# A change to a kernel

A Trainium2 kernel in raw Bass. Each change is traced through the code before it is run; then its result is given, and at the end why.

## The inputs

The reference program's inputs, by name, type and shape:

~~~text
x: float32 [4, 512, 512]
cond_2048: float32 [4, 512]
L0_attn_wq: float32 [512, 512]
L0_attn_wk: float32 [128, 512]
L0_attn_wv: float32 [128, 512]
L0_attn_wo: float32 [512, 512]
L0_cond2_W_ih: float32 [512, 1536]
L0_cond2_W_hh: float32 [512, 1536]
L0_cond2_b_ih: float32 [1536]
L0_cond2_b_hh: float32 [1536]
L0_ffn_gate_w: float32 [16, 512]
L0_ffn_w1: bfloat16 [16, 352, 512]
L0_ffn_w2: bfloat16 [16, 512, 352]
L0_ffn_w3: bfloat16 [16, 352, 512]
L0_ffn_sw1: bfloat16 [704, 512]
L0_ffn_sw2: bfloat16 [512, 704]
L0_ffn_sw3: bfloat16 [704, 512]
~~~

## The kernel

This version passes the check below. Parts that the changes do not touch are left out, as marked.

~~~python
from contextlib import ExitStack
import concourse.bass as bass
from concourse import mybir
P = 128
B, S, D = 4, 512, 512
NKV, G, HD = 8, 4, 16
E, TOPI, SI = 16, 352, 704
KT = D // P
ST = S // P
QT = NKV * G // 4
M3 = 3 * D // P
TB = 64
NBLK = S // TB
TOK = B * TB
SCH = -(-SI // P)
NCH = SCH + E * TOPI // P
NWG = (NCH - SCH) // 2
# ... lines 18 to 20 left out
QS = 2.0 ** -4
CREDIT = 1
COLS, HALFC = 32, 16
GIS = 4
HIDS, W2S = 10, 12
UP, DOWN = 8, 4
# ... lines 27 to 32 left out
def build(nc, a):
    with ExitStack() as ctx:
        def keep(name, shape, dt):
            return ctx.enter_context(nc.sbuf_tensor(name, shape, dt))
        ps = ctx.enter_context(nc.psum_tensor("ps", [P, 8, 512], F32))
        x2T = keep("x2T", [P, KT, B, S], F32)
        whh = keep("whh", [P, 2, KT, 3 * D], F16)
        wih = keep("wih", [P, 2, M3, KT, P], F16)
        bias = keep("bias", [P, 2, M3], F32)
# ... lines 42 to 47 left out
def attention(nc, a, ps, x2T, whh, wih, bias, spare, h):
    with ExitStack() as ctx:
        def sb(name, shape, dt):
            return ctx.enter_context(nc.sbuf_tensor(name, shape, dt))
        def sem(name):
            return ctx.enter_context(nc.semaphore(name))
        stage = sb("stage", [P, M3 * D], F32)
# ... lines 55 to 58 left out
        sums = sb("sums", [P, 8], F32)
        wsc = sb("wsc", [P, 4], F32)
        cs = sb("cs", [P, 2], F32)
        ones = sb("ones", [P, P], F32)
# ... lines 63 to 65 left out
        cst = sb("cst", [P, 8], F32)
# ... lines 67 to 71 left out
        qd = sb("qd", [P, 2, S], F16)
        share = sb("share", [P, ST * 4], F32)
        qq = sb("qq", [P, 2, QT, S], F16)
        va = sb("va", [P, 2, ST, NKV, 2 * HD], F32)
        mx = sb("mx", [P, ST, QT * 4], F32)
        nm = sb("nm", [P, ST, 4, QT * 4], F16)
        nmT = sb("nmT", [P, S], F16)
        ident = sb("ident", [P, P], F16)
        pairW = spare[:, 0:4 * S].bitcast(F16).rearrange("p (w k s) -> p w k s", w=2, k=KT)
        pairX = spare[:, 4 * S:8 * S].bitcast(F16).rearrange("p (w k s) -> p w k s", w=2, k=KT)
        gi0 = spare[:, 0:M3 * B * TB].rearrange("p (m b t) -> p m b t", m=M3, b=B)
        x2s = pairU[:].rearrange("p w k s -> p (w k s)")[:, 0:2 * KT * B * TB].rearrange("p (w k b t) -> p w k b t", w=2, k=KT, b=B)
        turned_out = dist[:, 0].rearrange("p (i r) -> p i r", r=32)
        scaled = dist[:, 1, 0:S // 2].rearrange("p (i r) -> p i r", r=HD)
        halves = dist[:, 2, 0:S // 2].bitcast(F16).rearrange("p (i w r) -> p i w r", w=2, r=HD)
        parts = stage[:, 4 * S:].rearrange("p (n s) -> p n s", n=8)
# ... lines 88 to 101 stand in the diff
        u_done, u_hi, u_lo = sem("u_done"), sem("u_hi"), sem("u_lo")
# ... lines 103 to 109 stand in the diff
        o_done, x2_done, x2s_hi, x2s_lo = sem("o_done"), sem("x2_done"), sem("x2s_hi"), sem("x2s_lo")
# ... lines 111 to 118 stand in the diff
                eng.wait_ge(sem, count)
# ... lines 120 to 125 stand in the diff
        def _(sp):
            def load_grid(b):
                need(sp, hat_abs, b * KT)
                sp.dma_start(grid[:], a["cond"][b:b + 1].to_broadcast([P, D])).then_inc(grid_in, 16)
            def load_x(b):
                sp.dma_start(x2T[:, :, b, :], a["xT"][b].rearrange("(k p) s -> p k s", p=P)).then_inc(x_in[b], 16)
            load_grid(0)
            sp.dma_start(cst[:], a["cst"]).then_inc(cst_in, 16)
            load_x(0)
            sp.dma_start(st_wk, a["wk"].rearrange("p k n -> p (k n)")).then_inc(wk_in, 16)
            sp.dma_start(st_wv, a["wv"].rearrange("p k n -> p (k n)")).then_inc(wv_in, 16)
            sp.dma_start(st_wq, a["wq"].rearrange("p k n -> p (k n)")).then_inc(wq_in, 16)
            for dst, src in ((negR, a["negR"]), (maskR, a["maskR"]), (sel, a["sel"]), (ident, a["ident"]), (bias, a["bias"])):
                sp.dma_start(dst[:], src).then_inc(const_in, 16)
            load_x(1)
# ... lines 141 to 160 stand in the diff
            nc.gpsimd.memset(ones[:], 1.0).then_inc(ones_set, 1)
            nc.gpsimd.memset(va[:], 1.0).then_inc(ones_set, 1)
            def next_grid(b):
                pool.wait_ge(grid_in, 16 * (b + 1))
                nc.gpsimd.tensor_scalar(grid[:], grid[:], 1.0, 0.5, ALU.add, ALU.mult).then_inc(grid_step, 1)
                pool.wait_ge(grid_step, 2 * b + 1)
                nc.gpsimd.tensor_scalar(grid[:], grid[:], float(D - 1), 0.0, ALU.mult, ALU.max).then_inc(grid_step, 1)
                pool.wait_ge(grid_step, 2 * b + 2)
                nc.gpsimd.tensor_scalar(grid[:], grid[:], float(D - 1), None, ALU.min).then_inc(grid_done, 1)
            def hat_low(b):
                pool.wait_ge(hat_hi, b + 1)
                nc.gpsimd.tensor_tensor(pairW[:, 1], dist[:], pairW[:, 0], ALU.subtract).then_inc(hat_lo, 1)
# ... lines 173 to 184 stand in the diff
                    nc.gpsimd.tensor_tensor(pairU[:, 1, n], parts[:, n], pairU[:, 0, n], ALU.subtract).then_inc(u_lo, 1)
            def x2(b):
                for n in range(KT):
                    pool.wait_ge(o_cp, b * KT + n + 1)
                    nc.gpsimd.tensor_tensor(x2T[:, n, b, :], parts[:, 4 + n], x2T[:, n, b, :], ALU.add).then_inc(x2_done, 1)
            def k_low(b):
# ... lines 191 to 221 stand in the diff
                        nc.gpsimd.tensor_tensor(x2s[:, 1, k, 0:B - 1], x2T[:, k, 0:B - 1, 0:TB], x2s[:, 0, k, 0:B - 1],
                                                ALU.subtract).then_inc(x2s_lo, 1)
        @block.scalar
        def _(act):
            def x_high(b):
                act.wait_ge(x_in[b], 16)
                need(act, u_done, b * KT)
                nc.scalar.copy(pairX[:, 0], x2T[:, :, b, :]).then_inc(x_hi, 1)
            def hat_part(b, k):
                act.wait_ge(grid_done, b + 1)
                need(act, hat_lo, b)
                need(act, on_split, (b - 2) * QT)
                nc.scalar.activation(dist[:, k], grid[:], ACT.Abs, bias=cst[:, k:k + 1]).then_inc(hat_abs, 1)
            def hat_end(b):
                act.wait_ge(hat_abs, (b + 1) * KT)
                nc.scalar.activation(dist[:], dist[:], ACT.Relu, bias=1.0, scale=-1.0).then_inc(hat_done, 1)
            def hat_high(b):
                act.wait_ge(hat_done, b + 1)
                need(act, u_done, b * KT)
                nc.scalar.copy(pairW[:, 0], dist[:]).then_inc(hat_hi, 1)
            def sign(dst, src, arrived):
                act.wait_ge(arrived, 16)
                nc.scalar.activation(dst, src, ACT.Sign).then_inc(signed, 1)
            def u_high(b):
                for n in range(KT):
                    act.wait_ge(u_done, b * KT + n + 1)
                    nc.scalar.copy(pairU[:, 0, n], ps[:, 6 + n % 2, :]).then_inc(u_hi, 1)
# ... lines 249 to 256 left out
            def u_parts(b):
                for n in range(KT):
                    act.wait_ge(u_done, b * KT + n + 1)
                    nc.scalar.copy(pairU[:, 0, n], ps[:, 6 + n % 2, :]).then_inc(u_hi, 1)
                    nc.scalar.copy(parts[:, n], ps[:, 6 + n % 2, :]).then_inc(u_cp, 1)
            def o_parts(b):
                for n in range(KT):
                    if b >= 0:
                        act.wait_ge(o_done, b * KT + n + 1)
                        act.wait_ge(cs_ready, 1)
                        nc.scalar.activation(parts[:, 4 + n], ps[:, 6 + n % 2, :], ACT.Identity, scale=cs[:, 1:2]).then_inc(o_cp, 1)
                    next_hat(b + 3, n)
            def kv_parts(b):
                for n in range(2):
                    act.wait_ge(k_done, b * 2 + n + 1)
                    act.wait_ge(u_lo, b * KT + n + 1)
                    nc.scalar.activation(kq[:, b % 2, 0, n], ps[:, 6 + n, :], ACT.Copy, scale=QS).then_inc(k_hi, 1)
                    nc.scalar.activation(parts[:, n], ps[:, 6 + n, :], ACT.Copy, scale=QS).then_inc(k_cp, 1)
                    next_hat(b + 1, KT + n)
                for n in range(2):
# ... lines 277 to 290 stand in the diff
                    nc.scalar.activation(kq[:, b % 2, 0, n], ps[:, 6 + n, :], ACT.Copy, scale=QS).then_inc(k_hi, 1)
                for n in range(2):
                    act.wait_ge(v_done, b * 2 + n + 1)
                    nc.scalar.copy(va[:, b % 2, 2 * n:2 * n + 2, :, 0:HD],
                                   ps[:, 6 + n, 0:2 * P].rearrange("p (t k d) -> p t k d", t=2, k=NKV)).then_inc(v_out, 1)
            def q_twice(b):
# ... lines 297 to 305 stand in the diff
                                         ACT.Identity, bias=bias[:, 0, m:m + 1]).then_inc(gi_done, 1)
            act.wait_ge(ones_set, 1)
            nc.scalar.activation(sums[:, 7:8], ones[:, 0:1], ACT.Abs).then_inc(primed, 1)
            act.wait_ge(cst_in, 16)
            for k in range(KT):
                hat_part(0, k)
            hat_end(0)
            hat_high(0)
# ... lines 314 to 369 stand in the diff
            def link(ins):
                steps[0] += 1
                ins.then_inc(dve_step, 1)
                dve.wait_ge(dve_step, steps[0])
            def u_low(b, n):
                dve.wait_ge(u_done, b * KT + n + 1)
                dve.wait_ge(u_hi, b * KT + n + 1)
                nc.vector.tensor_tensor(pairU[:, 1, n], ps[:, 6 + n % 2, :], pairU[:, 0, n], ALU.subtract).then_inc(u_lo, 1)
            def x2(b, n):
                dve.wait_ge(o_done, b * KT + n + 1)
                nc.vector.scalar_tensor_tensor(out=x2T[:, n, b, :], in0=ps[:, 6 + n % 2, :], scalar=cs[:, 1:2],
                                               in1=x2T[:, n, b, :], op0=ALU.mult, op1=ALU.add).then_inc(x2_done, 1)
            def k_low(b, n):
                dve.wait_ge(k_done, b * 2 + n + 1)
                dve.wait_ge(k_hi, b * 2 + n + 1)
# ... lines 385 to 394 stand in the diff
            def scales():
                dve.wait_ge(total, 1)
                link(nc.vector.tensor_reduce(wsc[:, 3:4], ps[:, 6, 3:7], AX.X, ALU.add))
                link(nc.vector.tensor_scalar(wsc[:, 3:4], wsc[:, 3:4], 1.0 / (2 * D * D), 1e-5, ALU.mult, ALU.max))
                for n, count in enumerate((2 * D * D, 2 * P * D, P * D)):
                    link(nc.vector.tensor_scalar(wsc[:, n:n + 1], ps[:, 6, n:n + 1], 1.0 / count, 1e-5, ALU.mult, ALU.max))
                link(nc.vector.tensor_tensor(cs[:, 0:1], wsc[:, 0:1], wsc[:, 1:2], ALU.mult))
                link(nc.vector.tensor_scalar(cs[:, 0:1], cs[:, 0:1], HD ** -0.5 / (QS * QS), None, ALU.mult))
                link(nc.vector.tensor_tensor(cs[:, 1:2], wsc[:, 2:3], wsc[:, 3:4], ALU.mult))
                dve.sem_inc(cs_ready, 1)
            dve.wait_ge(grid_in, 16)
            link(nc.vector.tensor_scalar(grid[:], grid[:], 1.0, 0.5, ALU.add, ALU.mult))
            link(nc.vector.tensor_scalar(grid[:], grid[:], float(D - 1), 0.0, ALU.mult, ALU.max))
            nc.vector.tensor_scalar(grid[:], grid[:], float(D - 1), None, ALU.min).then_inc(grid_done, 1)
# ... lines 409 to 412 left out
            nc.vector.tensor_tensor(pairX[:, 1], x2T[:, :, 0, :], pairX[:, 0], ALU.subtract).then_inc(x_lo, 1)
            dve.wait_ge(hat_hi, 1)
            nc.vector.tensor_tensor(pairW[:, 1], dist[:], pairW[:, 0], ALU.subtract).then_inc(hat_lo, 1)
            weigh(st_wk, sums[:, 1:2], wk_in)
            weigh(st_wv, sums[:, 2:3], wv_in)
            for n in range(KT):
                u_low(0, n)
                if n == 1:
                    weigh(st_wq, sums[:, 0:1], wq_in)
            for n in range(2):
                k_low(0, n)
# ... lines 424 to 430 stand in the diff
                for i in range(NP):
                    g, half = divmod(i, 2)
                    tile, st = divmod(g, ST)
                    h0 = 4 * tile + 2 * half
# ... lines 435 to 440 stand in the diff
                dve.wait_ge(nm_turned, b + 1)
                nc.vector.tensor_copy(nmT[:], ps[:, 6, 0:S // 2].bitcast(F16)).then_inc(nmT_done, 1)
                if b + 2 < B:
# ... lines 444 to 452 stand in the diff
                    link(nc.vector.tensor_copy(halves[:, :, 0], scaled))
                    link(nc.vector.tensor_tensor(halves[:, :, 1], scaled, halves[:, :, 0], ALU.subtract))
                    nc.vector.transpose(pairO[:, t].rearrange("p (i r) -> p i r", r=32),
                                        halves.rearrange("p i w r -> p i (w r)")).then_inc(on_split, 1)
            for n in range(KT):
                x2(B - 1, n)
            dve.wait_ge(x2s_hi, 2)
            nc.vector.tensor_tensor(x2s[:, 1, :, B - 1], x2T[:, :, B - 1, 0:TB], x2s[:, 0, :, B - 1], ALU.subtract).then_inc(x2s_lo, 1)
        @block.tensor
# ... lines 462 to 474 stand in the diff
                    out = claim(x2_done if b == B - 1 else o_cp, b * KT + n + 1)
                    for t in range(QT):
                        mm = pe.matmul(out, sgo[:, t, n * P:(n + 1) * P], pairO[:, t], start=(t == 0), stop=(t == QT - 1),
                                       skip_group_check=True)
                        if t == QT - 1:
                            mm.then_inc(o_done, 1)
                        yield
            def interpolate(b):
                pe.wait_ge(x_lo, b + 1)
                pe.wait_ge(hat_lo, b + 1)
                for n in range(KT):
                    out = claim(u_cp, (b - 1) * KT + n + 1) if b else claim(u_lo, n + 1)
                    for k in range(KT):
                        for w in range(2):
                            for x in range(2):
                                mm = pe.matmul(out, pairW[:, w, k, n * P:(n + 1) * P], pairX[:, x, k],
                                               start=(k + w + x == 0), stop=(k == KT - 1 and w + x == 2), skip_group_check=True)
# ... lines 492 to 501 stand in the diff
                        for u in range(2):
                            mm = pe.matmul(out, sgk[:, k, n], pairU[:, u, k], start=(k + u == 0), stop=(k == KT - 1 and u == 1),
                                           skip_group_check=True)
                            if k == KT - 1 and u == 1:
                                mm.then_inc(k_done, 1)
                            yield
                for n in range(2):
                    out = claim(v_out, b * 2 + n + 1)
                    for t in range(2):
                        at = (2 * n + t) * P
                        for k in range(KT):
                            for u in range(2):
                                mm = pe.matmul(out[:, t * P:(t + 1) * P], pairU[:, u, k, at:at + P], sgv[:, k],
                                               start=(t + k + u == 0), stop=(k == KT - 1 and u == 1), skip_group_check=True)
# ... lines 516 to 523 stand in the diff
                                           skip_group_check=True)
# ... lines 525 to 537 stand in the diff
                                mm = pe.matmul(out[:, 0:(last - first) * TB], wih[:, w, m, k], x2s[:, x, k, first:last].rearrange("p b t -> p (b t)"),
                                               start=(k + w + x == 0), stop=(k == KT - 1 and w + x == 2), skip_group_check=True)
                                if k == KT - 1 and w + x == 2:
                                    mm.then_inc(g_done, 1)
                                yield
            def beside_scores(b):
                if b + 1 < B:
# ... lines 545 to 557 stand in the diff
                for kk in range(2):
                    for j in range(4):
                        r = slice(32 * j, 32 * j + 32)
                        pe.matmul(ps[:, bank_of(n, j), 0:(st + 1) * P], qq[r, b % 2, tile, at], kq[r, b % 2, kk, tile % 2, 0:(st + 1) * P],
                                  start=(kk == 0), stop=False, skip_group_check=True)
                for c in range(4):
                    for j in range(4):
                        r = slice(32 * j, 32 * j + 32)
                        mm = pe.matmul(ps[:, bank_of(n, j), st * P + 32 * c:(st + 1) * P], negR[r, c], maskR[r, 0, c, 32 * c:P],
                                       start=False, stop=(c == 3), skip_group_check=True)
                        if c == 3 and j % 2:
                            mm.then_inc(s_full, 1)
            def weights_turned(b, g):
                tile, tt = divmod(g, ST)
# ... lines 572 to 575 left out
                for kk in range(2):
                    for j in range(4):
                        r = slice(32 * j, 32 * j + 32)
                        pe.matmul(ps[:, bank_of(n, j), tt * P:S], kq[r, b % 2, kk, tile % 2, at], qq[r, b % 2, tile, tt * P:S],
                                  start=(kk == 0), stop=False, skip_group_check=True)
                for j in range(4):
                    r = slice(32 * j, 32 * j + 32)
                    pe.matmul(ps[:, bank_of(n, j), tt * P:S], sel[r, tile], nmT[r, tt * P:S], start=False, stop=False,
                              skip_group_check=True)
                for c in range(4):
                    for j in range(4):
                        r = slice(32 * j, 32 * j + 32)
                        mm = pe.matmul(ps[:, bank_of(n, j), tt * P:tt * P + 32 * c + 32], negR[r, c], maskR[r, 1, c, 0:32 * c + 32],
                                       start=False, stop=(c == 3), skip_group_check=True)
                        if c == 3 and j % 2:
                            mm.then_inc(s_full, 1)
# ... lines 592 to 628 stand in the diff
                    mm = pe.transpose(ps[:, 6, st * 64:(st + 1) * 64].bitcast(F16), nm[:, st].rearrange("p j h -> p (j h)"), ident[:])
                mm.then_inc(nm_turned, 1)
                pe.wait_ge(nmT_done, b + 1)
                for g in range(NG):
# ... lines 633 to 644 stand in the diff
        def sb(name, shape, dt):
            return ctx.enter_context(nc.sbuf_tensor(name, shape, dt))
        def sem(name):
            return ctx.enter_context(nc.semaphore(name))
        gi1 = sb("gi1", [P, M3, B, TB], F32)
        gi = (spare[:, 0:M3 * B * TB].rearrange("p (m b t) -> p m b t", m=M3, b=B), gi1[:])
# ... lines 651 to 687 left out
        first = sb("first", [P, 2], F32)
# ... lines 689 to 691 left out
        xs_hi, xs_lo, g_done, g_out = sem("xs_hi"), sem("xs_lo"), sem("g_done2"), sem("g_out")
# ... lines 693 to 708 left out
        RB, ZB, NB, WB, YB = 0, 1, 2, 4, 5
        UB = (3, 7)
# ... lines 711 to 713 left out
        def need(eng, sem, count):
            if count > 0:
                eng.wait_ge(sem, count)
# ... lines 717 to 725 left out
        TURN, RESULT, EXPERTS = 7, 9, 10
# ... lines 727 to 732 left out
        LATE = sum(LEFT)
        def gated(i):
            return sum(1 for at in GATE if at <= i)
        UPS = [3, 10, 16, 22, 29, 34, 40, 46, 53, 60]
        DOWNS = [0] * EXPERTS
        for i in range(EXPERTS, TB):
# ... lines 739 to 741 left out
            total = UP * NCH - UPS[EXPERTS - 1] + DOWN * NCH - LATE + NWG - 1
# ... lines 743 to 751 left out
        def _(sp):
            for dst, src in ((gwf[:], a["gate"]), (ne[:], a["ne"]), (identf[:], a["identf"]), (owner[:], a["owner"])):
                sp.dma_start(dst, src).then_inc(init_in, 16)
            def send_gates(j):
                sp.wait_ge(g_out, j + 1)
                sp.dma_start(gi_dram[1 + j // M3, :, j % M3], gis[:, j % GIS].rearrange("p b t -> p (b t)")).then_inc(gi_sent[j % GIS], 16)
# ... lines 758 to 784 left out
        def _(pool):
# ... lines 786 to 849 left out
        def _(act):
# ... lines 851 to 856 left out
            def gates_out(j):
                act.wait_ge(g_done, j + 1)
                m = j % M3
                if j < M3:
                    out = gi1[:, m]
                else:
                    need(act, gi_sent[j % GIS], (j - M3) // GIS * 16)
                    out = gis[:, j % GIS]
                nc.scalar.activation(out, ps[:, YB + j % 2, 0:TOK].rearrange("p (b t) -> p b t", b=B), ACT.Identity,
                                     bias=bias[:, 0, m:m + 1]).then_inc(g_out, 1)
# ... lines 867 to 943 left out
        def _(dve):
# ... lines 945 to 1077 left out
        def _(pe):
            def scan_step(g):
                pe.wait_ge(h_ready, g + 1)
                for gate, (bank, done) in enumerate(((RB, r_done), (ZB, z_done), (NB, n_done))):
                    for k in range(KT):
                        for s in range(2):
                            for j in range(P // COLS):
                                at = gate * D + j * P
                                mm = pe.matmul(ps[j * COLS:(j + 1) * COLS, bank, 0:P], hcur[:, k], whh[:, s, k, at:at + P],
                                               start=(k + s == 0), stop=(k == KT - 1 and s == 1), skip_group_check=True)
                    mm.then_inc(done, 1)
            def later_gates():
                for j in range(GATES):
                    q, m = divmod(j, M3)
                    need(pe, g_out, j - 1)
                    for k in range(KT):
                        pe.wait_ge(xs_lo, q * KT + k + 1)
                        for w in range(2):
                            for x in range(2):
                                mm = pe.matmul(ps[:, YB + j % 2, 0:TOK], wih[:, w, m, k], xs[:, q % 2, x, k].rearrange("p b t -> p (b t)"),
# ... lines 1098 to 1101 left out
            def weigh(f, p):
# ... lines 1103 to 1106 left out
                for c in range(2):
                    mm = pe.matmul(ps[:, WB, c * TOK:(c + 1) * TOK], owner[:, 2 * p + c], dwT[:],
                                   start=(c == 0), stop=True, skip_group_check=True)
                mm.then_inc(weighed, 1)
            def up(f, c):
# ... lines 1112 to 1114 left out
                for w in range(2):
                    for k in range(KT):
                        for s in range(2):
                            mm = pe.matmul(ps[:, UB[u], w * TOK:(w + 1) * TOK], w13[:, u, w, k],
# ... lines 1119 to 1123 left out
            def down(f, c):
# ... lines 1125 to 1129 left out
                for d in range(KT):
                    for s in range(2):
                        mm = pe.matmul(ps[:, YB + d // 2, (d % 2) * TOK:(d % 2 + 1) * TOK], w2[:, n % W2S, d * P:(d + 1) * P],
# ... lines 1133 to 1146 left out
            def logits(f):
# ... lines 1148 to 1154 left out
                for t in range(2):
                    for k in range(KT):
                        for s in range(2):
                            mm = pe.matmul(ps[:, WB, t * 2 * E:(t + 1) * 2 * E],
# ... lines 1159 to 1162 left out
            def turn_weights(f):
                pe.wait_ge(routed, f + 1)
                for t in range(2):
                    mm = pe.transpose(ps[0:E, WB, (t + 1) * P:(t + 2) * P], left[:, t], identf[:])
# ... lines 1167 to 1202 left out
def kernel(x, cond_2048, L0_attn_wq, L0_attn_wk, L0_attn_wv, L0_attn_wo, L0_cond2_W_ih, L0_cond2_W_hh,
# ... lines 1204 to 1232 left out
    cst = np.zeros((P, 8), np.float32)
# ... lines 1234 to 1261 left out
~~~

## The check

Each version is built for the chip and then run in the instruction-level simulator with its race detector on. The run must end, and the outputs must be finite and agree with the reference within bounds. A version can fail by a data race, a semaphore race, a deadlock, NaN or inf, wrong values, a read of memory that it has not written, or a refusal by the build. The simulator fills memory that was never written with NaN and refuses most reads of bytes that still belong to an earlier tile.

## Change 1, to the kernel above

~~~diff
--- before.py
+++ after.py
@@ -88,14 +88,13 @@
         prob = stage[:, 4 * S:].rearrange("p (g j s) -> p g j s", g=2, j=4)
         st_wq, st_wk, st_wv = stage[:, 0:8 * S], stage[:, 8 * S:10 * S], stage[:, 10 * S:11 * S]
         st_wo = x2T[:, :, 2:4, :].rearrange("p k b s -> p k (b s)")
-        st_wih = stage[:, 0:KT * D].rearrange("p (k m) -> p k m", k=KT)
+        st_piece = stage[:, 0:KT * D].rearrange("p (k m) -> p k m", k=KT)
         cst_in, const_in, grid_in, h_in = sem("cst_in"), sem("const_in"), sem("grid_in"), sem("h_in")
         x_in = [sem("x_in%d" % b) for b in range(B)]
-        wk_in, wv_in, wq_in, wo_in, wih_in, whh_in = (
-            sem("wk_in"), sem("wv_in"), sem("wq_in"), sem("wo_in"), sem("wih_in"), sem("whh_in"))
+        wk_in, wv_in, wq_in, wo_in = sem("wk_in"), sem("wv_in"), sem("wq_in"), sem("wo_in")
         signed, summed, total, cs_ready = sem("signed"), sem("summed"), sem("total"), sem("cs_ready")
         ones_set, bias_ready = sem("ones_set"), sem("bias_ready")
-        wih_hi, wih_lo, whh_hi, whh_lo = sem("wih_hi"), sem("wih_lo"), sem("whh_hi"), sem("whh_lo")
+        piece_in, piece_hi, piece_lo = sem("piece_in"), sem("piece_hi"), sem("piece_lo")
         grid_done, grid_step = sem("grid_done"), sem("grid_step")
         hat_abs, hat_done, hat_hi, hat_lo = sem("hat_abs"), sem("hat_done"), sem("hat_hi"), sem("hat_lo")
         x_hi, x_lo = sem("x_hi"), sem("x_lo")
@@ -103,7 +102,7 @@
         k_done, k_hi, k_lo = sem("k_done"), sem("k_hi"), sem("k_lo")
         v_done, v_out = sem("v_done"), sem("v_out")
         q_done, q_dup, q_out = sem("q_done"), sem("q_dup"), sem("q_out")
-        u_cp, k_cp, q_cp, o_cp = sem("u_cp"), sem("k_cp"), sem("q_cp"), sem("o_cp")
+        u_cp, k_cp, o_cp = sem("u_cp"), sem("k_cp"), sem("o_cp")
         s_full, max_done, exp_done, pv_done = sem("s_full"), sem("max_done"), sem("exp_done"), sem("pv_done")
         nm_done, nm_turned, nmT_done = sem("nm_done"), sem("nm_turned"), sem("nmT_done")
         dve_step, pv_read, on_split, primed = sem("dve_step"), sem("pv_read"), sem("on_split"), sem("primed")
@@ -111,8 +110,13 @@
         g_done, gi_done = sem("g_done"), sem("gi_done")
         NG = QT * ST
         NP = 2 * NG
-        QUOTA = ([4, 5, 6, 7] * 8, [4, 6, 7, 9] * 8, [4, 6, 7, 9] * 8,
-                 [0] * 6 + [8] * 4 + [0] * 3 + [10] * 19)
+        QUOTA = ([3, 3, 4, 4] * 8, [3, 4, 5, 6] * 8, [3, 4, 5, 6] * 8,
+                 [0] * 4 + [3, 3, 3, 3] * 7)
+        HEADS_QUOTA = ([4, 4, 0, 0] * 8, [4, 4, 0, 0] * 8, [4, 4, 0, 0] * 8, [6, 6, 4, 0] * 8)
+        EARLY = 4
+        SCALES_AT = next(g for g in range(QT * ST) if sum(QUOTA[0][:g + 1]) > 4 * KT * KT)
+        PIECES = 2 * 3
+        PER_STAGE = 2
         block = ctx.enter_context(nc.Block())
         def need(eng, sem, count):
             if count > 0:
@@ -120,6 +124,12 @@
         def pair(n):
             at = 2 * (n % 3)
             return ps[:, at:at + 2, :]
+        def halves_of(n):
+            if n < 3:
+                return whh[:, 0, :, n * D:(n + 1) * D], whh[:, 1, :, n * D:(n + 1) * D], st_piece
+            m = slice((n - 3) * KT, (n - 2) * KT)
+            return (wih[:, 0, m].rearrange("p m k c -> p k m c"), wih[:, 1, m].rearrange("p m k c -> p k m c"),
+                    st_piece.rearrange("p k (m c) -> p k m c", m=KT))
         def bank_of(n, j):
             return 2 * ((n + j // 2) % 3) + j % 2
         @block.sync
@@ -141,20 +151,23 @@
             load_grid(1)
             sp.dma_start(st_wo, a["wo"].rearrange("p (k t) n -> p k (t n)", k=KT)).then_inc(wo_in, 16)
             sp.dma_start(h[:], a["h0"]).then_inc(h_in, 16)
+            def load_piece(n):
+                src, gate = ("W_hh", n) if n < 3 else ("W_ih", n - 3)
+                need(sp, piece_lo, n)
+                sp.dma_start(st_piece, a[src][:, :, gate * D:(gate + 1) * D]).then_inc(piece_in, 16)
             sp.wait_ge(signed, 3)
             sp.wait_ge(summed, 3)
-            sp.dma_start(stage[:].rearrange("p (k m) -> p k m", k=KT), a["W_hh"]).then_inc(whh_in, 16)
+            load_piece(0)
             sp.wait_ge(signed, 4)
             sp.wait_ge(summed, 4)
             load_x(2)
+            load_grid(2)
+            load_piece(1)
             load_x(3)
-            load_grid(2)
+            load_piece(2)
             load_grid(3)
-            sp.wait_ge(whh_lo, 1)
-            for gate in range(3):
-                need(sp, wih_hi, gate)
-                need(sp, wih_lo, gate)
-                sp.dma_start(st_wih, a["W_ih"][:, :, gate * D:(gate + 1) * D]).then_inc(wih_in, 16)
+            for n in range(3, PIECES):
+                load_piece(n)
             sp.wait_ge(h_in, 16)
         @block.gpsimd
         def _(pool):
@@ -173,12 +186,13 @@
             def x_low(b):
                 pool.wait_ge(x_hi, b + 1)
                 nc.gpsimd.tensor_tensor(pairX[:, 1], x2T[:, :, b, :], pairX[:, 0], ALU.subtract).then_inc(x_lo, 1)
+            def piece_low(n):
+                high, low, src = halves_of(n)
+                pool.wait_ge(piece_hi, n + 1)
+                nc.gpsimd.tensor_tensor(low, src, high, ALU.subtract).then_inc(piece_lo, 1)
             next_grid(1)
             hat_low(1)
             x_low(1)
-            pool.wait_ge(whh_hi, 1)
-            nc.gpsimd.tensor_tensor(whh[:, 1].rearrange("p k n -> p (k n)"), stage[:],
-                                    whh[:, 0].rearrange("p k n -> p (k n)"), ALU.subtract).then_inc(whh_lo, 1)
             def u_low(b):
                 for n in range(KT):
                     pool.wait_ge(u_cp, (b - 1) * KT + n + 1)
@@ -191,31 +205,23 @@
                 for n in range(2):
                     pool.wait_ge(k_cp, (b - 1) * 2 + n + 1)
                     nc.gpsimd.tensor_tensor(kq[:, b % 2, 1, n], parts[:, n], kq[:, b % 2, 0, n], ALU.subtract).then_inc(k_lo, 1)
-            def q_split(b):
-                for n in range(QT):
-                    pool.wait_ge(q_cp, (b - 1) * QT + n + 1)
-                    nc.gpsimd.tensor_tensor(qq[:, b % 2, n], parts[:, 4 + n % 4], qd[:, n % 2], ALU.add).then_inc(q_out, 1)
             for b in range(B):
-                if b:
-                    m = slice((b - 1) * KT, b * KT)
-                    pool.wait_ge(wih_hi, b)
-                    nc.gpsimd.tensor_tensor(wih[:, 1, m].rearrange("p m k c -> p k m c"),
-                                            st_wih.rearrange("p k (m c) -> p k m c", m=KT),
-                                            wih[:, 0, m].rearrange("p m k c -> p k m c"), ALU.subtract).then_inc(wih_lo, 1)
+                need(pool, on_split, b * QT)
+                if b + 1 < B:
+                    piece_low(PER_STAGE * b)
                 if b + 2 < B:
                     next_grid(b + 2)
                 if b + 1 < B:
                     u_low(b + 1)
+                    piece_low(PER_STAGE * b + 1)
+                if b:
+                    x2(b - 1)
                 if b + 2 < B:
                     x_low(b + 2)
-                if b:
-                    x2(b - 1)
                 if b + 1 < B:
                     k_low(b + 1)
                 if b + 2 < B:
                     hat_low(b + 2)
-                if b + 1 < B:
-                    q_split(b + 1)
                 if b == B - 1:
                     pool.wait_ge(x2s_hi, 1)
                     for k in range(KT):
@@ -277,14 +283,6 @@
                     act.wait_ge(v_done, b * 2 + n + 1)
                     nc.scalar.copy(va[:, b % 2, 2 * n:2 * n + 2, :, 0:HD],
                                    ps[:, 6 + n, 0:2 * P].rearrange("p (t k d) -> p t k d", t=2, k=NKV)).then_inc(v_out, 1)
-            def q_parts(b):
-                for n in range(QT):
-                    act.wait_ge(q_done, b * QT + n + 1)
-                    if n < 4 and b >= 2:
-                        act.wait_ge(x2_done, (b - 2) * KT + n + 1)
-                    act.wait_ge(q_out, b * QT + max(n - 1, n - 3, 0))
-                    nc.scalar.activation(qd[:, n % 2], ps[:, 6 + n % 2, :], ACT.Identity, scale=cst[:, 4:5]).then_inc(q_dup, 1)
-                    nc.scalar.activation(parts[:, 4 + n % 4], ps[:, 6 + n % 2, :], ACT.Copy, scale=QS).then_inc(q_cp, 1)
             def k_and_v(b):
                 for n in range(2):
                     act.wait_ge(k_done, b * 2 + n + 1)
@@ -297,9 +295,13 @@
                 for n in range(QT):
                     act.wait_ge(q_done, b * QT + n + 1)
                     need(act, q_out, b * QT + n - 1)
-                    nc.scalar.activation(qd[:, n % 2], ps[:, 6 + n % 2, :], ACT.Identity, scale=cst[:, 4:5]).then_inc(q_dup, 1)
-            def gi_part(first, last):
-                for m in range(M3):
+                    nc.scalar.activation(qd[:, n % 2], ps[:, n, :], ACT.Identity, scale=cst[:, 4:5]).then_inc(q_dup, 1)
+            def piece_high(n):
+                high, low, src = halves_of(n)
+                act.wait_ge(piece_in, 16 * (n + 1))
+                nc.scalar.copy(high, src).then_inc(piece_hi, 1)
+            def gi_part(first, last, count):
+                for m in range(count):
                     at = m + (0 if first == 0 else M3)
                     act.wait_ge(g_done, at + 1)
                     nc.scalar.activation(gi0[:, m, first:last], ps[:, 6 + m % 2, 0:(last - first) * TB].rearrange("p (b t) -> p b t", t=TB),
@@ -314,56 +316,50 @@
             sign(sgk[:].rearrange("p k n c -> p (k n c)"), st_wk, wk_in)
             sign(sgv[:].rearrange("p k c -> p (k c)"), st_wv, wv_in)
             u_high(0)
-            hat_end(1)
             sign(sgq[:].rearrange("p k n c -> p (k n c)"), st_wq, wq_in)
             act.wait_ge(ones_set, 2)
             k_and_v(0)
+            hat_end(1)
             hat_high(1)
             x_high(1)
             q_twice(0)
             sign(sgo[:].rearrange("p (k t) d -> p k (t d)", k=KT), st_wo, wo_in)
+            act.wait_ge(summed, 3)
             for b in range(B):
-                if b == 0:
-                    act.wait_ge(whh_in, 16)
-                    nc.scalar.copy(whh[:, 0].rearrange("p k n -> p (k n)"), stage[:]).then_inc(whh_hi, 1)
-                else:
-                    m = slice((b - 1) * KT, b * KT)
-                    act.wait_ge(wih_in, 16 * b)
-                    nc.scalar.copy(wih[:, 0, m].rearrange("p m k c -> p k m c"),
-                                   st_wih.rearrange("p k (m c) -> p k m c", m=KT)).then_inc(wih_hi, 1)
-                if b == 0:
-                    act.wait_ge(whh_lo, 1)
+                if b + 1 < B:
+                    piece_high(PER_STAGE * b)
+                act.wait_ge(q_done, (b + 1) * QT)
                 need(act, pv_done, b * NG)
                 if b + 1 < B:
                     u_parts(b + 1)
+                    piece_high(PER_STAGE * b + 1)
                 if b + 2 < B:
                     x_high(b + 2)
                 o_parts(b - 1)
                 if b + 1 < B:
                     kv_parts(b + 1)
-                    q_parts(b + 1)
                 if b == 0:
                     act.wait_ge(cs_ready, 1)
                 if b == B - 1:
                     act.wait_ge(bias_ready, 1)
                     act.wait_ge(x2_done, b * KT)
                     nc.scalar.copy(x2s[:, 0, :, 0:B - 1], x2T[:, :, 0:B - 1, 0:TB]).then_inc(x2s_hi, 1)
-                    gi_part(0, B - 1)
+                    gi_part(0, B - 1, EARLY)
                 for i in range(NP):
                     g, half = divmod(i, 2)
                     tt = g % ST
                     act.wait_ge(s_full, b * 2 * NP + NP + i + 1)
                     if i == 0 and b + 1 < B:
                         act.wait_ge(k_lo, (b + 2) * 2)
-                    if i == 2 and b + 1 < B:
-                        act.wait_ge(q_out, (b + 2) * QT)
+                    if i == 2 and b:
+                        act.wait_ge(x2_done, b * KT)
                     if g >= 2:
                         act.wait_ge(pv_done, b * NG + g - 1)
                     nc.scalar.activation(prob[:, g % 2, 2 * half:2 * half + 2, tt * P:S],
                                          pair(b * 2 * NP + NP + i)[:, :, tt * P:S], ACT.Exp, scale=cs[:, 0:1]).then_inc(exp_done, 1)
             act.wait_ge(x2_done, B * KT)
             nc.scalar.copy(x2s[:, 0, :, B - 1], x2T[:, :, B - 1, 0:TB]).then_inc(x2s_hi, 1)
-            gi_part(B - 1, B)
+            gi_part(B - 1, B, M3)
         @block.vector
         def _(dve):
             steps = [0]
@@ -385,10 +381,17 @@
                 nc.vector.scalar_tensor_tensor(out=kq[:, b % 2, 1, n], in0=ps[:, 6 + n, :], scalar=QS, in1=kq[:, b % 2, 0, n],
                                                op0=ALU.mult, op1=ALU.subtract).then_inc(k_lo, 1)
             def q_split(b, n):
+                bank = 7 if b else n
                 dve.wait_ge(q_done, b * QT + n + 1)
+                if b:
+                    nc.vector.tensor_scalar(qd[:, n % 2], ps[:, bank, :], cst[:, 4:5], None, ALU.mult).then_inc(q_dup, 1)
                 dve.wait_ge(q_dup, b * QT + n + 1)
-                nc.vector.scalar_tensor_tensor(out=qq[:, b % 2, n], in0=ps[:, 6 + n % 2, :], scalar=QS, in1=qd[:, n % 2],
+                nc.vector.scalar_tensor_tensor(out=qq[:, b % 2, n], in0=ps[:, bank, :], scalar=QS, in1=qd[:, n % 2],
                                                op0=ALU.mult, op1=ALU.add).then_inc(q_out, 1)
+            def gates_out(m):
+                dve.wait_ge(g_done, m + 1)
+                nc.vector.tensor_scalar(gi0[:, m, 0:B - 1], ps[:, 7, 0:(B - 1) * TB].rearrange("p (b t) -> p b t", t=TB),
+                                        bias[:, 0, m:m + 1], None, ALU.add).then_inc(gi_done, 1)
             def weigh(src, dst, arrived):
                 dve.wait_ge(arrived, 16)
                 nc.vector.tensor_reduce(dst, src, AX.X, ALU.add, apply_absolute_value=True).then_inc(summed, 1)
@@ -424,7 +427,6 @@
             weigh(st_wo, sums[:, 3:7], wo_in)
             for n in range(QT):
                 q_split(0, n)
-            scales()
             dve.wait_ge(const_in, 5 * 16)
             nc.vector.tensor_tensor(bias[:, 0, 0:2 * KT], bias[:, 0, 0:2 * KT], bias[:, 1, 0:2 * KT], ALU.add).then_inc(bias_ready, 1)
             for b in range(B):
@@ -435,6 +437,8 @@
                     dve.wait_ge(s_full, b * 2 * NP + i + 1)
                     nc.vector.tensor_reduce(mx[:, st, h0:h0 + 2], pair(b * 2 * NP + i)[:, :, 0:(st + 1) * P], AX.X,
                                             ALU.max).then_inc(max_done, 1)
+                    if b == 0 and i == 2 * SCALES_AT + 1:
+                        scales()
                 dve.wait_ge(max_done, (b + 1) * NP)
                 nc.vector.tensor_scalar(nm[:], mx[:].unsqueeze(2).to_broadcast([P, ST, 4, QT * 4]), -1.0, None,
                                         ALU.mult).then_inc(nm_done, 1)
@@ -444,9 +448,13 @@
                     dve.wait_ge(hat_lo, b + 3)
                 need(dve, o_done, b * KT)
                 for t in range(QT):
+                    if b + 1 < B:
+                        q_split(b + 1, t)
+                    else:
+                        gates_out(EARLY + t)
                     dve.wait_ge(pv_done, b * NG + (t + 1) * ST)
                     need(dve, on_split, b * QT + t)
-                    nc.vector.transpose(turned_out, ps[:, 6 + t % 2, :].rearrange("p (i r) -> p i r", r=32)).then_inc(pv_read, 1)
+                    nc.vector.transpose(turned_out, ps[:, 6, :].rearrange("p (i r) -> p i r", r=32)).then_inc(pv_read, 1)
                     dve.wait_ge(pv_read, b * QT + t + 1)
                     link(nc.vector.reciprocal(share[:], turned_out[:, :, HD]))
                     link(nc.vector.tensor_tensor(scaled, turned_out[:, :, 0:HD], share[:].unsqueeze(2).to_broadcast([P, ST * 4, HD]), ALU.mult))
@@ -462,13 +470,14 @@
         def _(pe):
             claimed = [0]
             held = {}
-            def claim(freed, count):
-                j = claimed[0] % 2
-                claimed[0] += 1
-                if j in held:
-                    pe.wait_ge(*held[j])
-                held[j] = (freed, count)
-                return ps[:, 6 + j, :]
+            def claim(freed, count, bank=None):
+                if bank is None:
+                    bank = 6 + claimed[0] % 2
+                    claimed[0] += 1
+                if bank in held:
+                    pe.wait_ge(*held[bank])
+                held[bank] = (freed, count)
+                return ps[:, bank, :]
             def out_product(b):
                 pe.wait_ge(on_split, (b + 1) * QT)
                 for n in range(KT):
@@ -492,10 +501,9 @@
                                 if k == KT - 1 and w + x == 2:
                                     mm.then_inc(u_done, 1)
                                 yield
-            def keys_values_queries(b):
+            def keys_values(b):
                 pe.wait_ge(u_lo, (b + 1) * KT)
-                if b == 0:
-                    pe.wait_ge(signed, 3)
+                pe.wait_ge(signed, 2)
                 for n in range(2):
                     out = claim(k_cp, (b - 1) * 2 + n + 1) if b else claim(k_lo, n + 1)
                     for k in range(KT):
@@ -516,8 +524,10 @@
                                 if t == 1 and k == KT - 1 and u == 1:
                                     mm.then_inc(v_done, 1)
                                 yield
+            def queries(b):
+                pe.wait_ge(signed, 3)
                 for n in range(QT):
-                    out = claim(q_cp, (b - 1) * QT + n + 1) if b else claim(q_out, n + 1)
+                    out = claim(q_out, b * QT + n + 1, 7 if b else n)
                     for k in range(KT):
                         for u in range(2):
                             mm = pe.matmul(out, sgq[:, k, n], pairU[:, u, k], start=(k + u == 0), stop=(k == KT - 1 and u == 1),
@@ -525,13 +535,19 @@
                             if k == KT - 1 and u == 1:
                                 mm.then_inc(q_done, 1)
                             yield
-            def first_gates(first, last):
+            def weight_sums():
+                sums_at = claim(cs_ready, 1)
+                claim(cs_ready, 1)
+                pe.wait_ge(summed, 4)
+                pe.wait_ge(ones_set, 2)
+                pe.matmul(sums_at[:, 0:7], ones[:], sums[:, 0:7], start=True, stop=True).then_inc(total, 1)
+                yield
+            def first_gates(first, last, begin, end, bank=None):
                 pe.wait_ge(x2s_lo, KT if first == 0 else KT + 1)
                 pe.wait_ge(x2s_hi, 1 if first == 0 else 2)
-                pe.wait_ge(wih_hi, 3)
-                pe.wait_ge(wih_lo, 3)
-                for m in range(M3):
-                    out = claim(gi_done, m + 1 + (0 if first == 0 else M3))
+                pe.wait_ge(piece_lo, PIECES)
+                for m in range(begin, end):
+                    out = claim(gi_done, m + 1 + (0 if first == 0 else M3), bank)
                     for k in range(KT):
                         for w in range(2):
                             for x in range(2):
@@ -545,13 +561,22 @@
                     yield from interpolate(b + 1)
                 if b:
                     yield from out_product(b - 1)
+                else:
+                    yield from weight_sums()
                 if b + 1 < B:
-                    yield from keys_values_queries(b + 1)
+                    yield from keys_values(b + 1)
                 else:
-                    yield from first_gates(0, B - 1)
+                    yield from first_gates(0, B - 1, 0, EARLY)
+            def beside_heads(b):
+                if b + 1 < B:
+                    yield from queries(b + 1)
+                else:
+                    yield from first_gates(0, B - 1, EARLY, M3, 7)
             def scores(b, g):
                 tile, st = divmod(g, ST)
                 n = b * 2 * NP + 2 * g
+                if st == 0 or b + tile == 0:
+                    pe.wait_ge(q_out, b * QT + (tile + 1 if b + tile else 4 if st == 0 else 6))
                 if g:
                     pe.wait_ge(max_done, b * NP + 2 * g - 1)
                 at = slice(st * P, (st + 1) * P)
@@ -592,37 +617,30 @@
             def heads_out(b, g):
                 tile, tt = divmod(g, ST)
                 pe.wait_ge(exp_done, b * NP + 2 * g + 2)
-                if tt == 0 and tile >= 2:
-                    pe.wait_ge(pv_read, b * QT + tile - 1)
+                if tt == 0 and tile:
+                    pe.wait_ge(pv_read, b * QT + tile)
                 for j in range(4):
-                    mm = pe.matmul(ps[32 * j:32 * j + 32, 6 + tile % 2, tt * P:S], va[:, b % 2, tt, 4 * (tile % 2) + j],
+                    mm = pe.matmul(ps[32 * j:32 * j + 32, 6, tt * P:S], va[:, b % 2, tt, 4 * (tile % 2) + j],
                                    prob[:, g % 2, j, tt * P:S], start=(tt == 0), stop=(tt == ST - 1), skip_group_check=True)
                 mm.then_inc(pv_done, 1)
-            def bank_free():
-                for j in range(2):
-                    pe.wait_ge(*held[j])
-            for _ in interpolate(0):
-                pass
-            for _ in keys_values_queries(0):
-                pass
-            sums_at = claim(cs_ready, 1)
-            claim(cs_ready, 1)
-            pe.wait_ge(summed, 4)
-            pe.wait_ge(ones_set, 2)
-            pe.matmul(sums_at[:, 0:7], ones[:], sums[:, 0:7], start=True, stop=True).then_inc(total, 1)
+            for part in (interpolate, keys_values, queries):
+                for _ in part(0):
+                    pass
             pe.wait_ge(const_in, 5 * 16)
             for b in range(B):
-                beside = beside_scores(b)
+                beside, within = beside_scores(b), beside_heads(b)
+                claimed[0] = 0
                 need(pe, exp_done, b * NP)
-                need(pe, q_out, (b + 1) * QT)
+                pe.wait_ge(k_lo, (b + 1) * 2)
                 for g in range(NG):
                     scores(b, g)
                     for _ in range(QUOTA[b][g]):
                         next(beside, None)
                 for _ in beside:
                     pass
-                bank_free()
+                pe.wait_ge(*held[6])
                 pe.wait_ge(nm_done, b + 1)
+                pe.wait_ge(v_out, (b + 1) * 2)
                 if b == 0:
                     pe.wait_ge(cs_ready, 1)
                 for st in range(ST):
@@ -633,12 +651,14 @@
                     weights_turned(b, g)
                     if g:
                         heads_out(b, g - 1)
+                    for _ in range(HEADS_QUOTA[b][g]):
+                        next(within)
                 heads_out(b, NG - 1)
-                for j in range(2):
-                    held[j] = (pv_read, (b + 1) * QT - 1 + j)
+                held[6] = (pv_read, (b + 1) * QT)
+            claimed[0] = 0
             for _ in out_product(B - 1):
                 pass
-            for _ in first_gates(B - 1, B):
+            for _ in first_gates(B - 1, B, 0, M3):
                 pass
 def scan_and_ffn(nc, a, ps, x2T, whh, wih, bias, spare, h, gi_dram):
     with ExitStack() as ctx:
~~~

### Trace

1. Hunks in order.
- Setup: `st_wih` becomes `st_piece`, stage columns 0..2047. The whh/wih semaphores become `piece_in/hi/lo`, and `q_cp` goes.
- Constants: new quotas, `EARLY=4`, `SCALES_AT`, 6 pieces, and `halves_of`.
- SP: weights arrive in six pieces, with x and grid loads between them.
- Pool: the whh/wih subtractions become `piece_low`, `q_split` goes, each stage waits `on_split`, and `x2` moves ahead of `x_low`.
- ACT: `q_parts` goes, `q_twice` reads bank n, `piece_high` is added, `hat_end(1)` moves, waits change, and `gi_part` takes a count.
- DVE: `q_split` for b>=1 uses bank 7, `gates_out` is new, `scales` moves inside stage 0, and heads are read from bank 6.
- PE: `claim` takes a bank; queries run beside heads; `weight_sums` is a generator; bank 6 serves heads and bank 7 the neighbours; score waits change.

2. Sizes: QT=8, ST=4, NG=32, NP=64, KT=4, M3=12.

3. Does `queries(0)` collide with the scores? It writes banks 0..7. Banks 6 and 7 wait for `v_out` through `held`; banks 0..5 are fresh. `scores(0,0)` has n=0 and uses banks 0..3, after `q_out` 4. `scores(0,1)` has n=2 and uses banks 4,5,0,1, after `q_out` 6. Tile 6 waits 7 and tile 7 waits 8, which also matches the readiness of `qq[tile]`. Each `q_out` follows `q_dup`, so the ACT read is covered too. `interpolate(1)` finds `held[6]=(q_out,7)` and `held[7]=(q_out,8)`.

4. Bank parity after `claimed[0] = 0`. Stage 0 claims 4 (u), 2 (sums), 2 (k), 2 (v). Every reader uses 6+n%2 or 6+n, and `scales` reads bank 6. Stages 1 and 2 claim 4, 4, 2, 2; stage 3 claims 4, then 4 gates read at 6+m%2. The tail claims 4, then 12 gates, again starting on bank 6. All agree.

5. `scales` inside the score loop. Interpolation yields 64 times. QUOTA[0] sums to 56 at g=15, 59, 62, then 66 at g=18, so SCALES_AT=18. PE issues scores(18), then the 65th `next` issues the sums matmul. DVE enters `scales` after i=37, whose scores are already issued. `keys_values(1)` claims bank 6 against `cs_ready`, which needs only `total`. The chain before it, `u_cp`, comes from ACT after `q_done` 8 and piece 0, neither needing later score maxima. No cycle.

6. `next(within)` has no default; can it raise StopIteration? `queries` yields 8*4*2=64 and [4,4,0,0]*8 is 64. Late gates yield 8*16=128 and [6,6,4,0]*8 is 128. The last `next` stops exactly at the last yield, with all matmuls issued.

7. Heads interlock. At g=4t PE claims bank 7 for query t and waits for t outputs of this batch. DVE's `q_split(b+1,t-1)` needs query t-1, finished in issue at g=4t-3, and the preceding transpose needs `heads_out(4t-5)`, issued at g=4t-4. At g=4t+1, `heads_out` tt=0 waits `pv_read` b*8+t, which needs `heads_out(4t-1)`, issued at g=4t. Progress holds for t=0, 4 and 7. Bank 6 is free before nm is turned, through `pe.wait_ge(*held[6])`, and the first head waits `nmT_done`.

8. `qd` reuse on DVE: is overwriting `qd[:, n % 2]` ordered after the n-2 reader? `q_done` for n comes from a matmul behind `held[7]=(q_out, b*QT+n)`, which covers it. The following read waits `q_dup`. ACT's eight increments of `q_dup` were waited for by DVE before stage 0, so the second producer is ordered. `cst[:,4:5]` reaches DVE through the same wait, ACT having waited `cst_in`.

9. Is `pairU` overwritten under the later queries? ACT waits `q_done` (b+1)*QT before `u_parts(b+1)`; in stage 1 this is 16, all of `queries(1)`. Pool follows `u_cp`. The x2s alias in stage 3 is behind `q_done` 32. `qq[(b+1)%2]` was last read in the heads of b-1, and TensorE matmuls complete in order, so the later `q_done` covers them.

10. Stage memory. `parts` and `prob` start at 4*S=2048, where `st_piece` ends, so they are disjoint. The removed whh wait once protected st_wq; `act.wait_ge(summed, 3)` and `q_done` 8 now cover both readers. `prob` slot 0 waits `k_lo`, behind Pool's u and k reads. Slot 1 (parts 4..7) waits `x2_done` b*KT. Stage 0 has no o parts to protect.

11. Pieces. Load n waits `piece_lo` n, which implies `piece_hi` n and `piece_in` 16n, so one semaphore never has two loads in flight. SP order is piece 0, x2, grid 2, piece 1, x3, piece 2, grid 3. Pool stage 1 wants piece 2, then grid 3, in the order SP sends them; grid 3 needs `hat_abs` 12, from stage 0's hat work. The body of `next_hat` is left out. Pieces 3..5 then follow in stages 1 and 2. Pool's `on_split` wait names only the preceding stage, whose `k_lo`, `hat_lo` and `u_lo` it has already issued. PE waits `piece_lo` 6 before gates.

12. Do DVE's `gates_out` calls race on `gi_done` or bias? m=4 claims bank 7 on `gi_done` 4, so ACT's four increments precede `g_done` 5. The tail's ACT increments follow `held[7]=(gi_done,12)`. Bias is ordered by `bias_ready`, ACT, `x2s_hi`, `x2s_lo`, PE, `g_done`. The `gi0` bytes alias pairW/pairX, last read by interpolation 3 in stage 2. PSUM input with a `[P,1]` SBUF scalar and SBUF output is legal for VectorE.

13. Moved waits: `k_lo` (b+1)*2 stands before scores and `v_out` (b+1)*2 before heads. `signed` 2 covers sgk and sgv, while `queries` waits 3. A bank-6 transpose on DVE beside bank-7 matmuls is no collision: the Trainium skill's PSUM page ties the error to one bank and quadrant.

14. Weighing: no fault was found. The riskiest new access is the bank-7 query stream beside bank-6 heads, closed by `claim(q_out, b * QT + n + 1, 7 if b else n)`. The remaining doubt is in the omitted hat scheduling and aliases. The forecast is a pass.

Verdict before the run: it passes the check (chance of passing: 86 in 100).

### Result

The version passed the check. It also gave the right result on a Trainium2 chip.

## Why change 1 passed

A near version failed with a data race:

~~~text
PsumBankConflict: PSUM bank conflict (core 0): PE WRITE(ps) and the earlier Activation READ(ps) both use PSUM bank 1, partitions 0-31, and nothing orders them: the earlier instruction is Activation instruction #27 and engine PE is only synchronized with Activation instructions through #26.
Prior Instruction I-267 : ACT Activation wait:S[q_done]>=2 out=[dt.float16@qd_set+512:[[1024, 128], [1, 512]]] in=[dt.float32@ps_set+512:[[4096, 128], [1, 512]], 0, dt.float32@cst_set+4:[[8, 128], [1, 1]], 0] func=ActivationFunctionType.Identity  update:S[q_dup]++1
[cut]
~~~

From that version to this one:

~~~diff
--- before.py
+++ after.py
@@ -115,5 +115,5 @@
         HEADS_QUOTA = ([4, 4, 0, 0] * 8, [4, 4, 0, 0] * 8, [4, 4, 0, 0] * 8, [6, 6, 4, 0] * 8)
         EARLY = 4
-        SCALES_AT = 2 + next(g for g in range(QT * ST) if sum(QUOTA[0][:g + 1]) > 4 * KT * KT)
+        SCALES_AT = next(g for g in range(QT * ST) if sum(QUOTA[0][:g + 1]) > 4 * KT * KT)
         PIECES = 2 * 3
         PER_STAGE = 2
@@ -576,6 +576,6 @@
                 tile, st = divmod(g, ST)
                 n = b * 2 * NP + 2 * g
-                if st == 0:
-                    pe.wait_ge(q_out, b * QT + tile + 1)
+                if st == 0 or b + tile == 0:
+                    pe.wait_ge(q_out, b * QT + (tile + 1 if b + tile else 4 if st == 0 else 6))
                 if g:
                     pe.wait_ge(max_done, b * NP + 2 * g - 1)
~~~

The weakest place is the start of stage 0. `queries(0)` now fills banks 0 to 7, and `q_twice` and `q_split` read bank `n`. The scores reuse banks 0 to 5 at once, and the old `need(pe, q_out, (b + 1) * QT)` is gone.

By `bank_of`, `scores(0, 0)` writes banks 0 to 3 and `scores(0, 1)` writes 4, 5, 0 and 1. The line `(tile + 1 if b + tile else 4 if st == 0 else 6)` waits for `q_out` 4 and then 6. Each `q_out` follows its `q_dup`, so both the ACT and the DVE reads of those banks are over.

The near version waited only for `tile + 1`, which is 1 at g=0. That covers query 0. Its message fits: the ACT instruction waits `S[q_done]>=2`, reads `ps_set+512` (bank 1) and is #27, while PE is ordered only through #26. A PE write into bank 1 was therefore unordered with query 1's read. The DVE read of bank 1 was likely exposed too, but the message does not name it.

The rule comes from the message and from the Trainium skill's PSUM page: two engines may not use one bank and quadrant at once. The other differing line, `SCALES_AT`, moves `scales` and plays no part in this pair. The near version on a chip: not run.

The trace in hindsight. The forecast was right. Step 3 decided it: banks 0 to 3 behind `q_out` 4, banks 4, 5, 0 and 1 behind `q_out` 6, with the ACT read covered through `q_dup`. Step 14 called the bank-7 stream riskiest, but the near run broke at the place step 3 had closed.

Recounted: 64 interpolation yields, 62 quota calls through g=17 and 66 through g=18, 64 and 128 calls beside the heads.

Step 11 rested partly on the left-out body of `next_hat`, and step 14 kept that doubt. The pass settles it for the simulator's run, and the separate chip run gave the right result.

To carry over. When a wait for all results is replaced by per-tile waits, count for each first write the PSUM banks it touches and require the semaphore value that frees the last of them, not only the value that makes its operand ready.
